# A change to a kernel

A Trainium2 kernel in raw Bass. Each change is traced through the code before it is run; then its result is given, and at the end why.

## The inputs

The reference program's inputs, by name, type and shape:

~~~text
x: float32 [16, 56, 128]
ctx_1024: float32 [16, 1500, 128]
mask_BxS2_bk0: bool [16, 1500]
mask_BxS_bk0: bool [16, 56]
g_xattn: float32 [2]
g_ffn: float32 [2]
L0_xattn_Wq: float32 [128, 1024]
L0_xattn_Wkv: float32 [128, 2048]
L0_xattn_Wout: float32 [1024, 128]
L0_xattn_bout: float32 [128]
L0_ffn_input_ids: int32 [2, 64]
L0_ffn_gate_w: float32 [16, 128]
L0_ffn_gate_b: float32 [16]
L0_ffn_w13: float32 [16, 128, 128]
L0_ffn_w2: float32 [16, 128, 64]
L0_ffn_w13_s: float32 [128, 128]
L0_ffn_w2_s: float32 [128, 64]
L1_xattn_Wq: float32 [128, 128]
L1_xattn_Wk: float32 [128, 128]
L1_xattn_Wv: float32 [128, 128]
L1_xattn_gru_wih: float32 [384, 128]
L1_xattn_gru_whh: float32 [384, 128]
L1_xattn_gru_bih: float32 [384]
L1_xattn_gru_bhh: float32 [384]
L1_xattn_slot_norm_w: float32 [128]
L1_xattn_input_norm_w: float32 [128]
L1_ffn_gate_w: float32 [128, 32]
L1_ffn_gate_b: float32 [32]
L1_ffn_w1: float32 [32, 128, 512]
L1_ffn_b1: float32 [32, 512]
L1_ffn_w2: float32 [32, 512, 128]
L1_ffn_b2: float32 [32, 128]
~~~

## The kernel

This version passes the check below. Parts that the changes do not touch are left out, as marked.

~~~python
from contextlib import ExitStack
import concourse.bass as bass
from concourse import mybir
F32 = mybir.dt.float32
BF16 = mybir.dt.bfloat16
I32 = mybir.dt.int32
U32 = mybir.dt.uint32
U8 = mybir.dt.uint8
ALU = mybir.AluOpType
ACT = mybir.ActivationFunctionType
AX = mybir.AxisListType
B, S, D, M = 16, 56, 128, 1500
T = B * S
HALF = T // 2
NT = T // 128
H, DH = 16, 64
QT = 128 // H
TILES = S // QT
BT = B * TILES
KB, KN = 4, M // 4
KP, KC = 125, 3
ITEMS = BT * KB
BIG = 1e30
NOTHING = BT
UNUSED = BT + 1
KEY_BUFS = 4
AHEAD = 2
E0, F0, TOP0, ROUTE = 16, 64, 4, 2.5
PAIRS = E0 // 2
PARTS = 96
CP, CC = 125, 12
GB = 8
GROUPS = B // GB
TWO = GB // 2
QS = 2 * S
ITERS = 3
STEPS = 4
TWO_HALVES = 2
CH = CC // 2
LOOK = 3
UNITS = TWO * ITERS
LAST = GROUPS * UNITS - 1
KW = 129
WIDE = 96
COL = 64
AW = CH * S + COL - S
E1, F1, TOP1, CAP = 32, 512, 2, 68
FC = F1 // 128
SLOTS = E1 * CAP
ST = SLOTS // 128
YC = (ST + 3) // 4
TRASH = SLOTS
EARLY = 8
ROW = D + 1
DEEP = 3
RESULTS = (4, 8, 12, 16, 20, 24, 28, 30, 32)
HIDDEN_BANK = (0, 1, 5)
XE_BANK = (4, 7, 4, 4, 4)
def build_program(nc, t):
    with ExitStack() as ctx:
        def sb(name, shape, dt=F32):
            return ctx.enter_context(nc.sbuf_tensor(name, shape, dt))
        def sem(name):
            return ctx.enter_context(nc.semaphore(name))
        mean_w = sb("mean_w", [128, 128])
        ones = sb("ones", [128, 128])
        ones_b = sb("ones_b", [128, 128], BF16)
        GI = sb("GI", [128, 2, 128])
        ident = GI[:, 1, :]
        before = sb("before", [128, 128])
# ... lines 71 to 76 left out
        gates = sb("gates", [128, 4])
        bout = sb("bout", [128, 1])
        xT = sb("xT", [128, T])
        xln = sb("xln", [128, T])
# ... lines 81 to 84 left out
        G = folded[:, 0:H * 128].rearrange("p (h j) -> p h j", h=H)
        MO = folded[:, H * 128:].rearrange("p (h j) -> p h j", h=H)
        MS = sb("MS", [128, 128])
# ... lines 88 to 133 left out
        ss = sb("ss", [QS, 2])
        rq = sb("rq", [QS, 2])
        minus_half = sb("minus_half", [QS, 1])
        eps_sum = sb("eps_sum", [QS, 1])
# ... lines 138 to 164 left out
        work = sb("work", [128, 4 * CC * S + 7 * HALF - 128])
# ... lines 166 to 168 left out
        def carve(n, where="region"):
            tile = {"region": region, "work": work, "early": early, "early_rest": early_rest}[where]
            used[where] += n
            assert used[where] <= tile.shape[1]
            return tile[:, used[where] - n:used[where]]
# ... lines 174 to 195 left out
        P = [carve(KN, "work") for _ in range(2)]
        PT = carve(KC * 128, "work").rearrange("p (c r) -> p c r", c=KC)
# ... lines 198 to 214 left out
        A_all = carve(8 * AW, "work")
        A = A_all.rearrange("p (e a h w) -> p e a h w", e=2, a=2, h=2)
        def shares_of(p, a, h):
            return A[:CP, p % 2, a, h, 0:CH * S].rearrange("p (c s) -> p c s", c=CH)
        UnN = carve(128, "work")
        pair_rows = ident[:, :].rearrange("p (i q) -> p i q", i=2)[:, :, 0:S]
        slots_x = carve(TWO * QS, "work").rearrange("p (a s) -> p a s", a=TWO)
        qT_all = carve(TWO * QS, "work")
        qT = qT_all.rearrange("p (a s) -> p a s", a=TWO)
        Un, rt, zt, nt, tmp = (carve(QS, "work") for _ in range(5))
        Pn = carve(128, "work")
        slot_sq = carve(2 * 128, "work").rearrange("p (a d) -> p a d", a=2)
        zero = carve(D, "work")
        nowhere = carve(ST, "work")
        late_w = region[:, :].rearrange("p (e c) -> p e c", c=2 * F1)
        xrow = folded[:, 0:TOP1 * NT * ROW].rearrange("p (k n d) -> p k n d", k=TOP1, n=NT)
        ysr = folded[:, TOP1 * NT * ROW:TOP1 * NT * ROW + SLOTS].rearrange("p (n d) -> p n d", n=ST)
        rtok = xln[:, :].rearrange("p (n d) -> p n d", n=NT)
        xeT = ln_tiles[:, 0:SLOTS + WIDE - CAP]
# ... lines 234 to 242 left out
        ps = ctx.enter_context(nc.psum_tensor("ps", [128, 8, 512], F32))
# ... lines 244 to 272 left out
        x_new = sem("x_new")
# ... lines 274 to 333 left out
        sl_ok = sem("sl_ok")
        q_proj = sem("q_proj")
        q_ss = sem("q_ss")
        q_eps = sem("q_eps")
# ... lines 338 to 358 left out
        gru_n = sem("gru_n")
        gru_new = sem("gru_new")
        gru_last = sem("gru_last")
# ... lines 362 to 384 left out
        def half(h):
            return slice(h * HALF, (h + 1) * HALF)
        def bcast(ap, n):
            return ap.unsqueeze(len(ap.shape)).to_broadcast([*ap.shape, n])
        def by_tile(ap):
            return ap.rearrange("p (b t q) -> p t b q", t=TILES, q=QT)
        def over_tiles(ap):
            return ap.unsqueeze(1).to_broadcast([ap.shape[0], NT, ap.shape[1]])
        def phases(eng, phase):
            for g in range(GROUPS):
                for c in (0, 1):
                    phase(g, c, g * UNITS + c)
                with eng.Fori(0, 2) as it:
                    for c in range(2, 6):
                        phase(g, c, eng.snap(it * TWO + (g * UNITS + c)))
                for c in (UNITS - 2, UNITS - 1):
                    phase(g, c, g * UNITS + c)
        def steps_ahead(g, c, m):
            over = (c + m // STEPS) // UNITS
            return (g + over, (c + m // STEPS) % TWO, m // STEPS, m % STEPS) if g + over < GROUPS else None
        def step_of(p, m):
            h, i = divmod(m, 2)
            return 2 * p + i, h, i
        def both(g, p, m):
            h = m // 2
            return slice(g * GB + 2 * p, g * GB + 2 * p + 2), slice(h * CH, (h + 1) * CH), h
        def cell_runs(g, c):
            return g > 0 or c > 0
        def cell_ends(g, c):
            return g > 0 or c > 1
        def leaves(c):
            return c < 2 or c >= UNITS - 2
        def renews(g, c):
            return c < UNITS - 2 or g + 1 < GROUPS
        def pair(g, p):
            return slice((g * TWO + p) * QS, (g * TWO + p + 1) * QS)
        def slot_tiles(g):
            return (RESULTS[g - 1] * CAP // 128 if g else 0), RESULTS[g] * CAP // 128
        def expert_rows_after(c):
            return 4 * c - 6
        @block.sync
        def _(sp):
            sp.dma_start(xT[:, :], t["xT"]).then_inc(ld_x, 16)
            def load_batch(dst, b, done):
                sp.dma_start(dst, t["ctx"][bass.ds(b, 1), :, :].rearrange("a p c -> (a p) c")).then_inc(done, 16)
# ... lines 430 to 457 left out
            def load_item(j, k):
                blk = sp.value_load(item_blk[0:1, bass.ds(j, 1)], min_val=0, max_val=B * KB - 1)
                sp.wait_ge(s_mm, j + 1)
                sp.dma_start(ictxT[k], t["ctxT_blk"][bass.ds(blk, 1), :, :].rearrange("a p c -> (a p) c")).then_inc(ld_itemT[k], 16)
                sp.dma_start(mask_row[k][0:1, 0:KN], t["kv_blk"][bass.ds(blk, 1), :]).then_inc(ld_itemT[k], 16)
# ... lines 463 to 469 left out
            for g in range(GROUPS):
# ... lines 471 to 477 left out
                for p in range(TWO):
# ... lines 479 to 482 left out
                    if g:
                        sp.wait_ge(u_mm, (g * UNITS - TWO + p + 1) * STEPS)
                    for s in (2 * p, 2 * p + 1):
                        sp.dma_start(keys_all[:, s * CC * KW:(s + 1) * CC * KW], t["ctx_wide"][g * GB + s]).then_inc(ld_keys[p], 16)
            sp.wait_ge(u_mm, GROUPS * UNITS * STEPS)
            for e in range(0, E1 - EARLY, 4):
                sp.dma_start(late_w[:, e:e + 4, :], t["w12"][:, EARLY + e:EARLY + e + 4, :]).then_inc(ld_late[e // 4], 16)
# ... lines 490 to 502 left out
        def _(gp):
            gp.memset(mean_w[:, :], 1.0 / D).then_inc(const, 1)
            gp.memset(ones[:, :], 1.0).then_inc(const, 1)
            gp.memset(ones_b[:, :], 1.0).then_inc(const, 1)
            gp.memset(eps_ln[:, :], 1e-5).then_inc(const, 1)
            gp.memset(eps_rms[:, :], 1e-6).then_inc(const, 1)
            gp.memset(minus_half[:, :], -0.5).then_inc(const, 1)
            gp.memset(eps_sum[:, :], 1e-6 * D).then_inc(const, 1)
            gp.memset(key_sel[:, :, :], 0.0).then_inc(const, 1)
            gp.memset(ident[:, :], 0.0).then_inc(const, 1)
# ... lines 513 to 558 left out
            def item_queries(j, k, loads):
                bt = gp.value_load(item_bt[0:1, bass.ds(j, 1)], min_val=0, max_val=BT)
                gp.wait_ge(ld_itemT[k], loads)
                gp.wait_ge(s_mm, j + 1)
                gp.tensor_copy(Qk[k].rearrange("p (h q) -> p h q", h=H), tilesT[:, :, bass.ds(bt * QT, QT)])
                gp.tensor_scalar(mask_b[k][0:1, 0:KN], mask_row[k][0:1, 0:KN], -1.0, BIG, ALU.add, ALU.mult).then_inc(q_tile, 1)
# ... lines 565 to 577 left out
            gp.wait_ge(pair_ok, 6)
            gp.wait_ge(x_new, 2)
            gp.memset(qT_all, 0.0).then_inc(q_pad, 1)
            gp.memset(A_all, 0.0).then_inc(a_pad, 1)
            gp.memset(zero, 0.0).then_inc(z_pad, 1)
            gp.iota(nowhere, pattern=[[1, ST]], base=TOP1 * T, channel_multiplier=ST,
                    allow_small_or_imprecise_dtypes=True).then_inc(z_pad, 1)
            gp.wait_ge(rk_sd, 1)
            def key_rms(g, p):
                gp.wait_ge(ld_keys[p], (g + 1) * 32)
                for s in (2 * p, 2 * p + 1):
                    gp.tensor_copy(keys[:, s, :, 128:KW], rms[:, g * GB + s, :].unsqueeze(2)).then_inc(key_col, 1)
            def slot_rms(x, a):
                gp.wait_ge(q_ss, x + 1)
                gp.tensor_tensor(ss[:, a:a + 1], ss[:, a:a + 1], eps_sum[:, :], ALU.add).then_inc(q_eps, 1)
                gp.wait_ge(q_eps, x + 1)
                gp.tensor_tensor(rq[:, a:a + 1], ss[:, a:a + 1], minus_half[:, :], ALU.pow).then_inc(q_pow, 1)
            for p in range(TWO):
                key_rms(0, p)
            gp.wait_ge(x_new, 4)
            gp.dma_start(early_w[:, :, :], t["w12"][:, 0:EARLY, :]).then_inc(ld_early, 16)
            def weights(g, p, v_, m):
                b, c, h = both(g, p, m)
                n = v_ * STEPS + m
                gp.wait_ge(a_rec, v_ * TWO_HALVES + (h + 1))
                gp.tensor_tensor(rs[:, :, c], rs[:, :, c], rkey[:, b, c], ALU.mult).then_inc(a_w, 1)
                gp.wait_ge(a_w, v_ * TWO_HALVES + (h + 1))
            def weigh(p, v_, m):
                s, h, a = step_of(p, m)
                c = slice(h * CH, (h + 1) * CH)
                gp.tensor_tensor(shares_of(p, a, h), shares_of(p, a, h), bcast(rs[:, a, c], S), ALU.mult).then_inc(a_att, 1)
            for x in range(2):
                slot_rms(x, x)
            def phase(g, c, v_):
                p = c % TWO
                weights(g, p, v_, 0)
                weigh(p, v_, 0)
                weigh(p, v_, 1)
                if renews(g, c):
                    slot_rms(v_ + 2, c % 2)
                weights(g, p, v_, 2)
                weigh(p, v_, 2)
                weigh(p, v_, 3)
                if c >= UNITS - 2 and g + 1 < GROUPS:
                    key_rms(g + 1, c - (UNITS - 2))
                if c < 2 and g:
                    key_rms(g, c + 2)
# ... lines 625 to 646 left out
        def _(act):
            def ln(k):
                for h in range(2):
                    act.wait_ge(ln_cent, 2 * k + h + 1)
                    act.activation(sq[:, half(h)], cen[:, half(h)], ACT.Square).then_inc(ln_sq, 1)
                act.wait_ge(ln_var, k + 1)
                act.activation(ln_s[:, :], ps[:, 2, 0:NT], ACT.Sqrt, bias=eps_ln[:, :]).then_inc(ln_sd, 1)
            act.wait_ge(const, CONSTS)
            ln(0)
            def squares(i, k, b):
                act.wait_ge(ld_mctx[k], i * 16 + 16)
                act.wait_ge(key_ss, b + 1)
                act.activation(msq[k % 2][:CP, :], mctx[k][:CP, :], ACT.Square).then_inc(key_sq, 1)
            for k in range(2):
                squares(0, k, k)
            for f in range(2):
                for q in range(4):
                    act.wait_ge(fold_mm, 4 * f + q + 1)
                    dst = (G, MO)[f].rearrange("p (m a) j -> p a m j", a=2)[:, q % 2, 4 * (q // 2):4 * (q // 2) + 4, :]
                    act.activation(dst, ps[:, 4 + q, :].rearrange("p (m j) -> p m j", m=4), ACT.Copy, scale=(DH ** -0.5 if f == 0 else 1.0)).then_inc(fold_ev, 1)
            def head_queries(b):
                for h in range(2):
                    act.wait_ge(qa_mm, b * 2 + (h + 1))
                    act.copy(tilesT[:, bass.ds(b, 1), half(h)], ps[:, h, 0:HALF].unsqueeze(1)).then_inc(qa_ev, 1)
# ... lines 671 to 678 left out
            act.wait_ge(ld_small, 16 * SMALL)
            act.activation(gates[:, :], gates_in[:, :], ACT.Tanh).then_inc(gates_ok, 1)
            def probabilities(j, k):
                act.wait_ge(m_neg, j + 1)
                act.activation(rescale[:, bass.ds(j, 1)], m_before[:, k:k + 1], ACT.Exp, bias=m_minus[:, k:k + 1])
                act.activation(P[k], ps[:, k, 0:KN], ACT.Exp, bias=m_minus[:, k:k + 1],
                               accum_out=l_block[:, bass.ds(j, 1)]).then_inc(p_exp, 1)
            def keep_result(j):
                dst = act.value_load(item_dst[0:1, bass.ds(j, 1)], min_val=0, max_val=UNUSED)
                act.wait_ge(ot_mm, j + 1)
                act.copy(tilesT[:, :, bass.ds(dst * QT, QT)], ps[:, 4, 0:128].rearrange("p (h q) -> p h q", h=H)).then_inc(ot_ev, 1)
            def load_rows(j, k):
                blk = act.value_load(item_blk[0:1, bass.ds(j, 1)], min_val=0, max_val=B * KB - 1)
                act.dma_start(ictx[k], t["ctx_blk"][bass.ds(blk, 1), :, :].rearrange("a p (c d) -> (a p) c d", c=KC)).then_inc(ld_item[k], 16)
# ... lines 693 to 718 left out
            act.wait_ge(g1_mm, 2)
            act.activation(GI[:, 0, :], ps[:, 6, 0:128], ACT.Copy, scale=wslot[:, 0:1]).then_inc(g1_ev, 1)
            act.copy(F1w[:, :], ps[:, 7, 0:3 * D]).then_inc(g1_ev, 1)
            ln(2)
            def exponentials(g, p, v_, m):
                s, h, a = step_of(p, m)
                b, n = g * GB + s, v_ * STEPS + m
                act.wait_ge(a_neg, v_ * TWO_HALVES + (h + 1))
                if not isinstance(n, int) or n >= 8:
                    act.wait_ge(u_mm, n - 7)
                for c in range(CH):
                    q = h * CH + c
                    i = act.activation(shares_of(p, a, h)[:, c, :], ps[:CP, 2 + 2 * h + a, c * S:(c + 1) * S], ACT.Exp,
                                       bias=nb[:, a, q:q + 1], scale=rkey[:, b, q:q + 1])
                i.then_inc(a_exp, 1)
            def gates_of(v):
                act.wait_ge(gate_mm, v + 1)
                act.activation(rt, ps[:, 0, 0:QS], ACT.Tanh, bias=hb[:, 0:1], scale=0.5).then_inc(gru_t, 1)
                act.activation(zt, ps[:, 0, QS:2 * QS], ACT.Tanh, bias=hb[:, 1:2], scale=0.5).then_inc(gru_t, 1)
            def candidate_of(v):
                act.wait_ge(gru_v, v * 2 + 2)
                act.activation(nt, tmp, ACT.Tanh, bias=bih[:, 2:3]).then_inc(gru_n, 1)
            def slot_sums(x, a):
                act.wait_ge(q_proj, x + 1)
                act.activation(slot_sq[:QS, a, :], ps[:QS, 7 - a, 128:256], ACT.Square, accum_out=ss[:, a:a + 1]).then_inc(q_ss, 1)
            act.wait_ge(a_pad, 1)
            for x in range(2):
                slot_sums(x, x)
            for m in range(LOOK):
                exponentials(0, 0, 0, m)
            def phase(g, c, v_):
                def exponentials_ahead(m):
                    to = steps_ahead(g, c, m)
                    if to:
                        exponentials(to[0], to[1], v_ + to[2], to[3])
                exponentials_ahead(3)
                if renews(g, c):
                    slot_sums(v_ + 2, c % 2)
                exponentials_ahead(4)
                if cell_runs(g, c):
                    gates_of(v_ - 1)
                exponentials_ahead(5)
                if cell_runs(g, c):
                    candidate_of(v_ - 1)
                exponentials_ahead(6)
            phases(act, phase)
            gates_of(LAST)
            candidate_of(LAST)
            ln(3)
            act.wait_ge(rt1, 3)
            act.activation(pr, lg, ACT.Exp).then_inc(rt1_exp, 1)
            for c in range(4):
                act.wait_ge(tok_mm, c + 1)
                j0, j1 = ((0, 4), (4, NT))[c % 2]
                src = ps[:, 4 + c, 0:(j1 - j0) * 128].rearrange("p (n d) -> p n d", d=D)
                if c < 2:
# ... lines 775 to 778 left out
            def expert_rows(c):
                w = min(512, SLOTS - 512 * c)
                act.wait_ge(xe_mm, c + 1)
                act.copy(xeT[:, 512 * c:512 * c + w], ps[:, XE_BANK[c], 0:w]).then_inc(xe_ev, 1)
            expert_rows(0)
            expert_rows(1)
            def slot_rows(g):
                j0, j1 = slot_tiles(g)
                act.wait_ge(yt_mm, g + 1)
                act.copy(ysr[:, j0:j1, :].rearrange("p n d -> p (n d)"), ps[:, 6 + g % 2, 0:(j1 - j0) * 128]).then_inc(yt_ev, 1)
# ... lines 789 to 801 left out
        def _(v):
            def ln(k):
                for h in range(2):
                    v.wait_ge(ln_mean, 2 * k + h + 1)
                    v.tensor_tensor(cen[:, half(h)], xT[:, half(h)], ps[:, h, 0:HALF], ALU.subtract).then_inc(ln_cent, 1)
                v.wait_ge(ln_sd, k + 1)
                v.reciprocal(ln_s[:, :], ln_s[:, :]).then_inc(ln_rec, 1)
                v.wait_ge(ln_rec, k + 1)
                diag = rstd.rearrange("p (n d) -> p n d", n=NT)
                for j0, j1 in ((0, 4), (4, NT)):
                    v.tensor_tensor(diag[:, j0:j1, :], ident[:, :].unsqueeze(1).to_broadcast([128, j1 - j0, 128]),
                                    bcast(ln_s[:, j0:j1], 128), ALU.mult).then_inc(ln_diag, 1)
                for h in range(2):
                    v.wait_ge(ln_bc, 2 * k + h + 1)
                    v.tensor_tensor(xln[:, half(h)], cen[:, half(h)], ps[:, h, 0:HALF], ALU.mult).then_inc(ln_out, 1)
            def chain(signal):
                count = [0]
                def step(ins, wait=True):
                    count[0] += 1
                    ins.then_inc(signal, 1)
                    if wait:
                        v.wait_ge(signal, count[0])
                step.count = count
                return step
# ... lines 826 to 835 left out
            def key_squares(b, k):
                v.wait_ge(key_sq, b + 1)
                v.tensor_reduce(sumsq[:, bass.ds(b, 1), :], msq[k][:CP, :].rearrange("p (a c d) -> p a c d", a=1, d=D),
                                AX.X, ALU.add).then_inc(key_ss, 1)
# ... lines 840 to 863 left out
            for b in range(KB):
                step(v.tensor_scalar(lists_w[:, b, 1:2], btidx[:, :], float(KB), float(b), ALU.mult, ALU.add), wait=False)
                step(v.tensor_scalar(lists_w[:, b, 3:4], bidx[:, :], -1.0, float(TILES), ALU.mult, ALU.add), wait=False)
                step(v.tensor_copy(first_w[:, b, :], firstc[:, b:b + 1].to_broadcast([BT, 128])), wait=False)
            step(v.scalar_tensor_tensor(btidx[:, :], btidx[:, :], float(TILES), bidx[:, :], ALU.mult, ALU.add))
            for b in range(KB):
# ... lines 870 to 900 left out
            def block_maximum(j, k):
                v.wait_ge(s_mm, j + 3)
                v.scalar_tensor_tensor(m_before[:, k:k + 1], m_run[:, :], not_first[:, bass.ds(j, 1)],
                                       first_neg[:, bass.ds(j, 1)], ALU.mult, ALU.add).then_inc(m_prev, 1)
                v.tensor_reduce(m_block[:, k:k + 1], ps[:, k, 0:KN], AX.X, ALU.max).then_inc(s_max, 1)
                v.wait_ge(m_prev, j + 1)
                v.wait_ge(s_max, j + 1)
                v.tensor_tensor(m_run[:, :], m_block[:, k:k + 1], m_before[:, k:k + 1], ALU.max).then_inc(m_new, 1)
                v.wait_ge(m_new, j + 1)
                v.tensor_scalar(m_minus[:, k:k + 1], m_run[:, :], -1.0, None, ALU.mult).then_inc(m_neg, 1)
            def accumulate(j):
                v.wait_ge(p_exp, j + 1)
                v.scalar_tensor_tensor(l_run[:, :], l_run[:, :], rescale[:, bass.ds(j, 1)], l_block[:, bass.ds(j, 1)],
                                       ALU.mult, ALU.add).then_inc(l_ok, 1)
                v.wait_ge(l_ok, j + 1)
                v.reciprocal(l_inv[:, :], l_run[:, :]).then_inc(rl_ok, 1)
                v.wait_ge(o_mm, j + 3)
                v.scalar_tensor_tensor(acc, acc, rescale[:, bass.ds(j, 1)], ps[:, 3, 0:128],
                                       ALU.mult, ALU.add).then_inc(acc_ok, 1)
                v.wait_ge(acc_ok, j + 1)
                v.wait_ge(rl_ok, j + 1)
                v.tensor_scalar(On, acc, l_inv[:, :], None, ALU.mult).then_inc(on_ok, 1)
# ... lines 923 to 1001 left out
            for h in range(2):
                v.scalar_tensor_tensor(xT[:, half(h)], ps[:, 4 + h, 0:HALF], gates[:, 2:3], xT[:, half(h)],
                                       ALU.mult, ALU.add).then_inc(x_new, 1)
            v.wait_ge(x_new, 4)
            ln(2)
            v.wait_ge(rk_ok, 1)
            v.wait_ge(ln_out, 6)
            v.wait_ge(hb_ok, 2)
            def maxima(p, v_, m):
                s, h, a = step_of(p, m)
                n = v_ * STEPS + m
                v.wait_ge(a_mm, n + 1)
                v.tensor_reduce(ps[:CP, 2 + 2 * h + a, 400:400 + CH],
                                ps[:CP, 2 + 2 * h + a, 0:CH * S].rearrange("p (c s) -> p c s", s=S),
                                AX.X, ALU.max).then_inc(a_max, 1)
            def negated(g, p, v_, m):
                b, c, h = both(g, p, m)
                v.wait_ge(a_max, v_ * STEPS + (m + 2))
                v.scalar_tensor_tensor(nb[:, :, c], ps[:CP, 2 + 2 * h:4 + 2 * h, 400:400 + CH], -1.0, rkey[:, b, c],
                                       ALU.mult, ALU.mult).then_inc(a_neg, 1)
            def sums(p, v_, m):
                s, h, a = step_of(p, m)
                n = v_ * STEPS + m
                c = slice(h * CH, (h + 1) * CH)
                v.wait_ge(a_exp, n + 1)
                v.tensor_reduce(sm[:, a, c], shares_of(p, a, h), AX.X, ALU.add).then_inc(a_sum, 1)
            def reciprocals(p, v_, m):
                b, c, h = both(0, p, m)
                n = v_ * STEPS + m
                v.wait_ge(a_sum, n + 2)
                if not isinstance(n, int) or n >= 4:
                    v.wait_ge(a_att, n - 2)
                v.reciprocal(rs[:, :, c], sm[:, :, c]).then_inc(a_rec, 1)
            def update(v_, bank):
                v.wait_ge(u_mm, (v_ + 1) * STEPS)
                v.tensor_scalar(zr[:, :], ps[:, bank, 128:KW], 1e-6, None, ALU.add).then_inc(z_add, 1)
                v.wait_ge(z_add, v_ + 1)
                v.reciprocal(zr[:, :], zr[:, :]).then_inc(z_rec, 1)
                v.wait_ge(z_rec, v_ + 1)
                v.tensor_scalar(UnN, ps[:, bank, 0:128], zr[:, :], None, ALU.mult).then_inc(un_ok, 1)
            def gru_inputs(v_):
                v.wait_ge(ut_mm, v_ + 1)
                v.tensor_scalar(Un, ps[:, 1, 0:QS], wkey[:, 0:1], None, ALU.mult).then_inc(u_ok, 1)
            def gru_candidate(v_):
                v.wait_ge(gru_t, v_ * 2 + 2)
                v.scalar_tensor_tensor(tmp, rt, 1.0, ps[:, 1, QS:2 * QS], ALU.add, ALU.mult).then_inc(gru_v, 1)
                v.wait_ge(gru_v, v_ * 2 + 1)
                v.scalar_tensor_tensor(tmp, tmp, 0.5, ps[:, 1, 0:QS], ALU.mult, ALU.add).then_inc(gru_v, 1)
            def gru_slots_new(v_, p, dst):
                v.wait_ge(gru_n, v_ + 1)
                v.tensor_tensor(rt, slots_x[:, p, :], nt, ALU.subtract).then_inc(gru_new, 1)
                v.wait_ge(gru_new, v_ * 2 + 1)
                v.scalar_tensor_tensor(rt, zt, 1.0, rt, ALU.add, ALU.mult).then_inc(gru_new, 1)
                v.wait_ge(gru_new, v_ * 2 + 2)
                return v.scalar_tensor_tensor(dst, rt, 0.5, nt, ALU.mult, ALU.add)
            def finish(v_, g, p):
                gru_slots_new(v_, p, tmp).then_inc(gru_last, 1)
                v.wait_ge(gru_last, g * TWO + p + 1)
                v.scalar_tensor_tensor(xT[:, pair(g, p)], tmp, gates[:, 1:2], xT[:, pair(g, p)], ALU.mult, ALU.add).then_inc(x_new, 1)
            def first_slots(g, p):
                v.tensor_copy(slots_x[:, p, :], xln[:, pair(g, p)]).then_inc(sl_ok, 1)
            def slot_norm(x, a):
                v.wait_ge(q_pow, x + 1)
                v.tensor_scalar(Pn[:QS, :], ps[:QS, 7 - a, 0:128], rq[:, a:a + 1], None, ALU.mult).then_inc(q_sn, 1)
            def queries(x, p, bank):
                v.wait_ge(q_mm, x + 1)
                v.tensor_scalar(qT[:, p, 0:QS], ps[:, bank, 256:256 + QS], wkey[:, 0:1], None, ALU.mult).then_inc(q_ok, 1)
            for x in range(2):
                first_slots(0, x)
            v.wait_ge(q_pad, 1)
            v.wait_ge(a_pad, 1)
            for x in range(2):
                slot_norm(x, x)
                queries(x, x, 6 + (x + 1) % 2)
            for m in (0, 2):
                maxima(0, 0, m)
                maxima(0, 0, m + 1)
                negated(0, 0, 0, m)
            sums(0, 0, 0)
            def phase(g, c, v_):
                old = (c - 2) % TWO
                p = c % TWO
                def maxima_ahead(m):
                    to = steps_ahead(g, c, m)
                    if to:
                        maxima(to[1], v_ + to[2], to[3])
                def negated_ahead(m):
                    to = steps_ahead(g, c, m)
                    if to:
                        negated(to[0], to[1], v_ + to[2], to[3])
                def sums_ahead(m):
                    to = steps_ahead(g, c, m)
                    if to:
                        sums(to[1], v_ + to[2], to[3])
                if (g, c) != (0, 0) and (c == 0 or renews(g, c - 1)):
                    queries(v_ + 1, (c + 1) % TWO, 6 + c % 2)
                sums_ahead(1)
                if cell_runs(g, c):
                    update(v_ - 1, 6 + (c + 1) % 2)
                reciprocals(p, v_, 0)
                if cell_ends(g, c):
                    if leaves(c):
                        finish(v_ - 2, g - (c < 2), old)
                    else:
                        gru_slots_new(v_ - 2, old, slots_x[:, old, :]).then_inc(sl_ok, 1)
                if leaves(c) and renews(g, c):
                    first_slots(g + (c >= 2), old)
                maxima_ahead(4)
                maxima_ahead(5)
                if cell_runs(g, c):
                    gru_inputs(v_ - 1)
                negated_ahead(4)
                sums_ahead(2)
                sums_ahead(3)
                reciprocals(p, v_, 2)
                if renews(g, c):
                    slot_norm(v_ + 2, c % 2)
                maxima_ahead(6)
                maxima_ahead(7)
                sums_ahead(4)
                if cell_runs(g, c):
                    gru_candidate(v_ - 1)
                negated_ahead(6)
            phases(v, phase)
            finish(LAST - 1, GROUPS - 1, TWO - 2)
            update(LAST, 6 + LAST % 2)
            gru_inputs(LAST)
            gru_candidate(LAST)
            finish(LAST, GROUPS - 1, TWO - 1)
            v.wait_ge(x_new, 4 + TWO * GROUPS)
            ln(3)
            step = chain(rt1)
            v.wait_ge(lg1_mm, 1)
            logits = ps[:, 0, 0:NT * E1].rearrange("p (n e) -> p n e", n=NT)
# ... lines 1136 to 1171 left out
            def results(g):
                e0, e1 = (RESULTS[g - 1] if g else 0), RESULTS[g]
                v.wait_ge(ye_mm, e1)
                v.tensor_tensor(ysT[:, e0 * CAP:e1 * CAP].rearrange("p (c n) -> p c n", n=CAP),
                                ps[:, 2 + g % 2, 0:(e1 - e0) * CAP].rearrange("p (c n) -> p c n", n=CAP),
                                bcast(b2T[:, e0:e1], CAP), ALU.add).then_inc(ye_ok, 1)
# ... lines 1178 to 1194 left out
        def _(pe):
            def keep_busy(n, x=xT[:, half(0)]):
                for _ in range(n):
                    pe.matmul(ps[:, 3, 0:x.shape[1]], mean_w[:, :], x, start=True, stop=True)
            def ln(k):
                for h in range(2):
                    if k:
                        pe.wait_ge(x_new, 4 + TWO * GROUPS if k == 3 else 2 * k - 1 + h)
                    pe.matmul(ps[:, h, 0:HALF], mean_w[:, :], xT[:, half(h)], start=True, stop=True).then_inc(ln_mean, 1)
                if k:
                    keep_busy(2)
                for j in range(NT):
                    pe.wait_ge(ln_sq, 2 * k + (1 if (j + 1) * 128 <= HALF else 2))
                    mm = pe.matmul(ps[:, 2, j:j + 1], sq[:, j * 128:(j + 1) * 128], mean_w[:, 0:1], start=True, stop=True)
                mm.then_inc(ln_var, 1)
                if k:
                    keep_busy(2)
                for h in range(2):
                    pe.wait_ge(ln_diag, 2 * k + h + 1)
                    pe.wait_ge(ln_cent, 2 * k + 2)
                    pe.matmul(ps[:, h, 0:HALF], ones[:, :], rstd[:, half(h)], start=True, stop=True).then_inc(ln_bc, 1)
            pe.wait_ge(const, CONSTS)
            pe.wait_ge(ld_x, 16)
# ... lines 1218 to 1231 left out
            for b in range(B):
                pe.wait_ge(key_add3, b + 2)
                pe.matmul(ps[:B, 3, 0:CC // 4 * 128], key_sel[:, b, :], padd[b % 2][:CP, :],
                          start=(b == 0), stop=(b == B - 1), skip_group_check=True).then_inc(key_sum, 1)
                for h in range(2):
                    if b:
# ... lines 1238 to 1261 left out
            def item_scores(j, k, loads):
                pe.wait_ge(ld_itemT[k], loads)
                pe.wait_ge(q_tile, j + 1)
                pe.matmul(ps[:, k, 0:KN], Qk[k], ictxT[k], start=True, stop=False)
                pe.matmul(ps[:, k, 0:KN], ones_b[0:1, :], mask_b[k][0:1, 0:KN], start=False, stop=True).then_inc(s_mm, 1)
            def transpose_result(j):
                pe.wait_ge(on_ok, j + 1)
                pe.wait_ge(ot_ev, j + 1)
                pe.matmul(ps[:, 4, 0:128], On, ident[:, :], start=True, stop=True).then_inc(ot_mm, 1)
# ... lines 1271 to 1312 left out
            def hidden(j):
                pair, h = divmod(j, 2)
                p = 128 if pair < PAIRS else F0
                if j >= 2:
                    pe.wait_ge(e0_up, j - 1)
                for g in range(2):
                    w = w13[:, g, pair * 2 * F0:(pair + 1) * 2 * F0] if pair < PAIRS else ws[:, g * F0:(g + 1) * F0]
                    mm = pe.matmul(ps[:p, 2 * (j % 2) + g, 0:HALF], w, xln[:, half(h)], start=True, stop=True)
                mm.then_inc(e0_mm, 1)
            def shares(j):
                pair, h = divmod(j, 2)
                if pair < PAIRS:
                    if j >= 2:
                        pe.wait_ge(e0_h, j - 1)
                    pe.matmul(ps[:, 6 + j % 2, 0:HALF], pair_sel[:PARTS, pair, :], combT[:PARTS, half(h)],
                              start=True, stop=True).then_inc(e0_share, 1)
# ... lines 1329 to 1341 left out
            def down(j):
                pair, h = divmod(j, 2)
                if pair < PAIRS:
                    pe.wait_ge(e0_h, j + 1)
                else:
                    pe.wait_ge(e0_up, j + 1)
                w, x = (w2p[:, pair, :], hh[j % 2]) if pair < PAIRS else (w2s[:, :], hh[j % 2][:F0, :])
                pe.matmul(ps[:, 4 + h, 0:HALF], w, x, start=(pair == 0), stop=(pair == PAIRS),
                          skip_group_check=True).then_inc(e0_y, 1)
            last = 2 * (PAIRS + 1)
            for j in range(last):
# ... lines 1353 to 1361 left out
            pe.wait_ge(g1_ev, 2)
            def by_columns(out, w, x, start=True, stop=True, **more):
                for r0, r1 in ((0, COL), (COL, w.shape[1])):
                    mm = pe.matmul(out[r0:r1], w[:, r0:r1], x, start=start, stop=stop, **more)
                return mm
            def scores(g, p, v_, m):
# ... lines 1368 to 1379 left out
                mm.then_inc(a_mm, 1)
            def update(g, p, v_, h, bank):
                pe.wait_ge(a_att, v_ * STEPS + (2 * h + 2))
                if h == 0:
                    pe.wait_ge(key_col, g * GB + 2 * p + 2)
                    if not isinstance(v_, int) or v_ >= 2:
                        pe.wait_ge(un_ok, v_ - 1)
                for c in range(CH):
                    for i in range(2):
                        mm = pe.matmul(ps[i * COL:(i + 1) * COL, bank, 0:KW], A[:CP, p % 2, i, h, c * S:c * S + COL],
                                       keys[:, 2 * p + i, h * CH + c, :],
                                       start=(h == 0 and c == 0), stop=(h == 1 and c == CH - 1), skip_group_check=True)
                mm.then_inc(u_mm, 2)
            def gru_start(v_, p):
                if not isinstance(v_, int) or v_ > 0:
                    pe.wait_ge(gru_v, v_ * 2)
                pe.wait_ge(un_ok, v_ + 1)
                by_columns(ps[:, 1, 0:QS], UnN, pair_rows)
                for gate in range(2):
                    by_columns(ps[:, 0, gate * QS:(gate + 1) * QS], whh[:, gate * D:(gate + 1) * D],
                               slots_x[:, p, :], start=(gate == 0), stop=False, skip_group_check=True)
                by_columns(ps[:, 1, QS:2 * QS], whh[:, 2 * D:3 * D], slots_x[:, p, :], stop=False, skip_group_check=True)
                by_columns(ps[:, 1, QS:2 * QS], bhn[:, :], ones[0:1, 0:QS], start=False, skip_group_check=True).then_inc(ut_mm, 1)
            def gru_gates(v_):
                pe.wait_ge(u_ok, v_ + 1)
                for gate in range(2):
                    by_columns(ps[:, 0, gate * QS:(gate + 1) * QS], F1w[:, gate * D:(gate + 1) * D], Un,
                               start=False, stop=True, skip_group_check=True)
                by_columns(ps[:, 1, 0:QS], F1w[:, 2 * D:3 * D], Un).then_inc(gate_mm, 1)
            def slot_proj(x, p, bank):
                pe.wait_ge(sl_ok, x + 1)
                if not isinstance(x, int) or x >= 3:
                    pe.wait_ge(un_ok, x - 2)
                if not isinstance(x, int) or x >= 2:
                    pe.wait_ge(q_ok, x - 1)
                by_columns(ps[:, bank, 0:256], slots_x[:, p, :], GI[:, :, :].rearrange("p a d -> p (a d)")).then_inc(q_proj, 1)
            def queries(x, bank):
                pe.wait_ge(q_sn, x + 1)
                by_columns(ps[:, bank, 256:256 + QS], Pn[:QS, :], ident[:QS, 0:QS]).then_inc(q_mm, 1)
            for x in range(2):
                slot_proj(x, x, 6 + (x + 1) % 2)
            keep_busy(2)
            for x in range(2):
                queries(x, 6 + (x + 1) % 2)
            for m in range(STEPS):
                scores(0, 0, 0, m)
            def phase(g, c, v_):
                def scores_ahead(m):
                    to = steps_ahead(g, c, m)
                    if to:
                        scores(to[0], to[1], v_ + to[2], to[3])
                scores_ahead(4)
                scores_ahead(5)
                if cell_runs(g, c):
                    gru_start(v_ - 1, (c - 1) % TWO)
                if renews(g, c):
                    slot_proj(v_ + 2, (c + 2) % TWO, 6 + (c + 1) % 2)
                scores_ahead(6)
                scores_ahead(7)
                if cell_runs(g, c):
                    gru_gates(v_ - 1)
                update(g, c % TWO, v_, 0, 6 + c % 2)
                if renews(g, c):
                    queries(v_ + 2, 6 + (c + 1) % 2)
                update(g, c % TWO, v_, 1, 6 + c % 2)
            phases(pe, phase)
            gru_start(LAST, TWO - 1)
            gru_gates(LAST)
            ln(3)
            pe.wait_ge(ln_out, 8)
            for j in range(NT):
                mm = pe.matmul(ps[:, 0, j * E1:(j + 1) * E1], xln[:, j * 128:(j + 1) * 128], gw1[:, :], start=True, stop=True)
            mm.then_inc(lg1_mm, 1)
            for c in range(4):
# ... lines 1454 to 1466 left out
            def expert_rows(c):
                pe.wait_ge(ld_xe[c // 2 and 1], 16)
                if c >= 2:
                    pe.wait_ge(xe_ev, c)
                for j in range(4 * c, min(4 * c + 4, ST)):
                    mm = pe.transpose(ps[:, XE_BANK[c], j % 4 * 128:(j % 4 + 1) * 128], xe[:, j, 0:D], ident[:, :])
                mm.then_inc(xe_mm, 1)
            expert_rows(0)
            expert_rows(1)
            def weights(e):
                return early_w[:, e, :] if e < EARLY else late_w[:, e - EARLY, :]
# ... lines 1478 to 1492 left out
            def result(e):
                g = next(g for g, e1 in enumerate(RESULTS) if e < e1)
                e0 = RESULTS[g - 1] if g else 0
                if e == e0 and g >= 2:
                    pe.wait_ge(ye_ok, g - 1)
                pe.wait_ge(h_ok, e + 1)
                for c in range(FC):
                    for r0 in (0, COL):
                        w0 = F1 + c * 128 + r0
                        mm = pe.matmul(ps[r0:r0 + COL, 2 + g % 2, (e - e0) * CAP:(e - e0) * CAP + WIDE], weights(e)[:, w0:w0 + COL],
                                       hT[e % DEEP][:, c * CAP:c * CAP + WIDE], start=(c == 0), stop=(c == FC - 1))
                mm.then_inc(ye_mm, 1)
            def slot_rows(g):
                pe.wait_ge(ye_ok, g + 1)
                if g >= 2:
                    pe.wait_ge(yt_ev, g - 1)
                j0, j1 = slot_tiles(g)
                for j in range(j0, j1):
                    mm = pe.transpose(ps[:, 6 + g % 2, (j - j0) * 128:(j - j0 + 1) * 128], ysT[:, j * 128:(j + 1) * 128], ident[:, :])
                mm.then_inc(yt_mm, 1)
# ... lines 1513 to 1524 left out
SMALL = 21
CONSTS = 28
PLAN_LISTS = 38
Y_KEEP = 4
def kernel(**inputs):
# ... lines 1530 to 1534 left out
    def heads(w):
        return w.T.reshape(H // 2, 2 * DH, D).transpose(1, 0, 2)
    def rows128(x):
        return np.pad(x, ((0, 0), (0, 128 - x.shape[1]), (0, 0)))
# ... lines 1539 to 1583 left out
    tensors = {k: nc.dram_tensor(f"in_{k}", v.shape, U8 if v.dtype == bool else _mybir.dt.from_np(v.dtype),
                                 kind="ExternalInput").ap()
               for k, v in arrays.items()}
    tensors["xe_scratch"] = nc.dram_tensor("xe_scratch", (SLOTS + TOP1 * T, ROW), _mybir.dt.float32).ap()
    tensors["ys_scratch"] = nc.dram_tensor("ys_scratch", (TOP1 * T + SLOTS, D), _mybir.dt.float32).ap()
    tensors["out"] = nc.dram_tensor("out_x", (T, D), _mybir.dt.float32, kind="ExternalOutput").ap()
# ... lines 1590 to 1593 left out
~~~

## The check

Each version is built for the chip and then run in the instruction-level simulator with its race detector on. The run must end, and the outputs must be finite and agree with the reference within bounds. A version can fail by a data race, a semaphore race, a deadlock, NaN or inf, wrong values, a read of memory that it has not written, or a refusal by the build. The simulator fills memory that was never written with NaN and refuses most reads of bytes that still belong to an earlier tile.

## Change 1, to the kernel above

~~~diff
--- before.py
+++ after.py
@@ -221,7 +221,7 @@
         slots_x = carve(TWO * QS, "work").rearrange("p (a s) -> p a s", a=TWO)
         qT_all = carve(TWO * QS, "work")
         qT = qT_all.rearrange("p (a s) -> p a s", a=TWO)
-        Un, rt, zt, nt, tmp = (carve(QS, "work") for _ in range(5))
+        Un, rt, zt, nt, tmp, dn = (carve(QS, "work") for _ in range(6))
         Pn = carve(128, "work")
         slot_sq = carve(2 * 128, "work").rearrange("p (a d) -> p a d", a=2)
         zero = carve(D, "work")
@@ -588,8 +588,6 @@
                 for s in (2 * p, 2 * p + 1):
                     gp.tensor_copy(keys[:, s, :, 128:KW], rms[:, g * GB + s, :].unsqueeze(2)).then_inc(key_col, 1)
             def slot_rms(x, a):
-                gp.wait_ge(q_ss, x + 1)
-                gp.tensor_tensor(ss[:, a:a + 1], ss[:, a:a + 1], eps_sum[:, :], ALU.add).then_inc(q_eps, 1)
                 gp.wait_ge(q_eps, x + 1)
                 gp.tensor_tensor(rq[:, a:a + 1], ss[:, a:a + 1], minus_half[:, :], ALU.pow).then_inc(q_pow, 1)
             for p in range(TWO):
@@ -606,10 +604,45 @@
                 s, h, a = step_of(p, m)
                 c = slice(h * CH, (h + 1) * CH)
                 gp.tensor_tensor(shares_of(p, a, h), shares_of(p, a, h), bcast(rs[:, a, c], S), ALU.mult).then_inc(a_att, 1)
+            def slot_squares(x, p):
+                if not isinstance(x, int) or x >= 2:
+                    gp.wait_ge(q_proj, x - 1)
+                gp.wait_ge(sl_ok, x + 1)
+                gp.tensor_tensor(slot_sq[:, p % 2, 0:QS], slots_x[:, p, :], slots_x[:, p, :], ALU.mult).then_inc(q_ss, 1)
+            def slots_new(v_, p, dst):
+                gp.wait_ge(gru_n, v_ + 1)
+                gp.tensor_tensor(dn, slots_x[:, p, :], nt, ALU.subtract).then_inc(gru_new, 1)
+                gp.tensor_scalar(zt, zt, 0.5, 0.5, ALU.mult, ALU.add).then_inc(gru_new, 1)
+                gp.wait_ge(gru_new, v_ * 3 + 2)
+                gp.tensor_tensor(dn, zt, dn, ALU.mult).then_inc(gru_new, 1)
+                gp.wait_ge(gru_new, v_ * 3 + 3)
+                return gp.tensor_tensor(dst, dn, nt, ALU.add)
+            def finish(v_, g, p):
+                n = g * TWO + p
+                gp.wait_ge(x_new, 4 + n)
+                slots_new(v_, p, dn).then_inc(gru_last, 1)
+                gp.wait_ge(gru_last, 2 * n + 1)
+                gp.tensor_tensor(dn, dn, gates[:, 1:2].to_broadcast([128, QS]), ALU.mult).then_inc(gru_last, 1)
+                gp.wait_ge(gru_last, 2 * n + 2)
+                gp.tensor_tensor(xT[:, pair(g, p)], dn, xT[:, pair(g, p)], ALU.add).then_inc(x_new, 1)
+            def first_slots(g, p):
+                gp.tensor_copy(slots_x[:, p, :], xln[:, pair(g, p)]).then_inc(sl_ok, 1)
+            for x in range(2):
+                slot_squares(x, x)
             for x in range(2):
                 slot_rms(x, x)
             def phase(g, c, v_):
                 p = c % TWO
+                old = (c - 2) % TWO
+                if cell_ends(g, c):
+                    if leaves(c):
+                        finish(v_ - 2, g - (c < 2), old)
+                    else:
+                        slots_new(v_ - 2, old, slots_x[:, old, :]).then_inc(sl_ok, 1)
+                if leaves(c) and renews(g, c):
+                    first_slots(g + (c >= 2), old)
+                if renews(g, c):
+                    slot_squares(v_ + 2, old)
                 weights(g, p, v_, 0)
                 weigh(p, v_, 0)
                 weigh(p, v_, 1)
@@ -731,19 +764,16 @@
                     i = act.activation(shares_of(p, a, h)[:, c, :], ps[:CP, 2 + 2 * h + a, c * S:(c + 1) * S], ACT.Exp,
                                        bias=nb[:, a, q:q + 1], scale=rkey[:, b, q:q + 1])
                 i.then_inc(a_exp, 1)
-            def gates_of(v):
+            def gates_of(v, old_slots):
+                if old_slots:
+                    act.wait_ge(*old_slots)
                 act.wait_ge(gate_mm, v + 1)
                 act.activation(rt, ps[:, 0, 0:QS], ACT.Tanh, bias=hb[:, 0:1], scale=0.5).then_inc(gru_t, 1)
                 act.activation(zt, ps[:, 0, QS:2 * QS], ACT.Tanh, bias=hb[:, 1:2], scale=0.5).then_inc(gru_t, 1)
             def candidate_of(v):
                 act.wait_ge(gru_v, v * 2 + 2)
                 act.activation(nt, tmp, ACT.Tanh, bias=bih[:, 2:3]).then_inc(gru_n, 1)
-            def slot_sums(x, a):
-                act.wait_ge(q_proj, x + 1)
-                act.activation(slot_sq[:QS, a, :], ps[:QS, 7 - a, 128:256], ACT.Square, accum_out=ss[:, a:a + 1]).then_inc(q_ss, 1)
             act.wait_ge(a_pad, 1)
-            for x in range(2):
-                slot_sums(x, x)
             for m in range(LOOK):
                 exponentials(0, 0, 0, m)
             def phase(g, c, v_):
@@ -752,17 +782,16 @@
                     if to:
                         exponentials(to[0], to[1], v_ + to[2], to[3])
                 exponentials_ahead(3)
-                if renews(g, c):
-                    slot_sums(v_ + 2, c % 2)
                 exponentials_ahead(4)
                 if cell_runs(g, c):
-                    gates_of(v_ - 1)
+                    n = (g - (c < 2)) * TWO + (c - 2) % TWO
+                    gates_of(v_ - 1, cell_ends(g, c) and ((gru_last, 2 * n + 1) if leaves(c) else (sl_ok, v_ + 3)))
                 exponentials_ahead(5)
                 if cell_runs(g, c):
                     candidate_of(v_ - 1)
                 exponentials_ahead(6)
             phases(act, phase)
-            gates_of(LAST)
+            gates_of(LAST, (gru_last, 2 * (GROUPS * TWO - 2) + 1))
             candidate_of(LAST)
             ln(3)
             act.wait_ge(rt1, 3)
@@ -1048,18 +1077,20 @@
                 v.wait_ge(gru_v, v_ * 2 + 1)
                 v.scalar_tensor_tensor(tmp, tmp, 0.5, ps[:, 1, 0:QS], ALU.mult, ALU.add).then_inc(gru_v, 1)
             def gru_slots_new(v_, p, dst):
+                before_it = 3 * (LAST - 1) + 2 * (v_ - (LAST - 1))
                 v.wait_ge(gru_n, v_ + 1)
                 v.tensor_tensor(rt, slots_x[:, p, :], nt, ALU.subtract).then_inc(gru_new, 1)
-                v.wait_ge(gru_new, v_ * 2 + 1)
+                v.wait_ge(gru_new, before_it + 1)
                 v.scalar_tensor_tensor(rt, zt, 1.0, rt, ALU.add, ALU.mult).then_inc(gru_new, 1)
-                v.wait_ge(gru_new, v_ * 2 + 2)
+                v.wait_ge(gru_new, before_it + 2)
                 return v.scalar_tensor_tensor(dst, rt, 0.5, nt, ALU.mult, ALU.add)
             def finish(v_, g, p):
                 gru_slots_new(v_, p, tmp).then_inc(gru_last, 1)
-                v.wait_ge(gru_last, g * TWO + p + 1)
+                v.wait_ge(gru_last, 2 * (GROUPS * TWO - 2) + v_ - (LAST - 1) + 1)
                 v.scalar_tensor_tensor(xT[:, pair(g, p)], tmp, gates[:, 1:2], xT[:, pair(g, p)], ALU.mult, ALU.add).then_inc(x_new, 1)
-            def first_slots(g, p):
-                v.tensor_copy(slots_x[:, p, :], xln[:, pair(g, p)]).then_inc(sl_ok, 1)
+            def slot_sums(x, a):
+                v.wait_ge(q_proj, x + 1)
+                v.tensor_tensor(ss[:, a:a + 1], ps[:QS, 7 - a, 128:129], eps_sum[:, :], ALU.add).then_inc(q_eps, 1)
             def slot_norm(x, a):
                 v.wait_ge(q_pow, x + 1)
                 v.tensor_scalar(Pn[:QS, :], ps[:QS, 7 - a, 0:128], rq[:, a:a + 1], None, ALU.mult).then_inc(q_sn, 1)
@@ -1067,9 +1098,11 @@
                 v.wait_ge(q_mm, x + 1)
                 v.tensor_scalar(qT[:, p, 0:QS], ps[:, bank, 256:256 + QS], wkey[:, 0:1], None, ALU.mult).then_inc(q_ok, 1)
             for x in range(2):
-                first_slots(0, x)
+                v.tensor_copy(slots_x[:, x, :], xln[:, pair(0, x)]).then_inc(sl_ok, 1)
             v.wait_ge(q_pad, 1)
             v.wait_ge(a_pad, 1)
+            for x in range(2):
+                slot_sums(x, x)
             for x in range(2):
                 slot_norm(x, x)
                 queries(x, x, 6 + (x + 1) % 2)
@@ -1079,7 +1112,6 @@
                 negated(0, 0, 0, m)
             sums(0, 0, 0)
             def phase(g, c, v_):
-                old = (c - 2) % TWO
                 p = c % TWO
                 def maxima_ahead(m):
                     to = steps_ahead(g, c, m)
@@ -1098,31 +1130,27 @@
                 sums_ahead(1)
                 if cell_runs(g, c):
                     update(v_ - 1, 6 + (c + 1) % 2)
+                maxima_ahead(4)
                 reciprocals(p, v_, 0)
-                if cell_ends(g, c):
-                    if leaves(c):
-                        finish(v_ - 2, g - (c < 2), old)
-                    else:
-                        gru_slots_new(v_ - 2, old, slots_x[:, old, :]).then_inc(sl_ok, 1)
-                if leaves(c) and renews(g, c):
-                    first_slots(g + (c >= 2), old)
-                maxima_ahead(4)
                 maxima_ahead(5)
+                negated_ahead(4)
+                sums_ahead(2)
                 if cell_runs(g, c):
                     gru_inputs(v_ - 1)
-                negated_ahead(4)
-                sums_ahead(2)
+                if renews(g, c):
+                    slot_sums(v_ + 2, c % 2)
                 sums_ahead(3)
                 reciprocals(p, v_, 2)
                 if renews(g, c):
                     slot_norm(v_ + 2, c % 2)
                 maxima_ahead(6)
                 maxima_ahead(7)
-                sums_ahead(4)
                 if cell_runs(g, c):
                     gru_candidate(v_ - 1)
                 negated_ahead(6)
+                sums_ahead(4)
             phases(v, phase)
+            v.wait_ge(x_new, 4 + TWO * GROUPS - 2)
             finish(LAST - 1, GROUPS - 1, TWO - 2)
             update(LAST, 6 + LAST % 2)
             gru_inputs(LAST)
@@ -1412,7 +1440,9 @@
                     pe.wait_ge(un_ok, x - 2)
                 if not isinstance(x, int) or x >= 2:
                     pe.wait_ge(q_ok, x - 1)
-                by_columns(ps[:, bank, 0:256], slots_x[:, p, :], GI[:, :, :].rearrange("p a d -> p (a d)")).then_inc(q_proj, 1)
+                by_columns(ps[:, bank, 0:128], slots_x[:, p, :], GI[:, 0, :], skip_group_check=True)
+                pe.wait_ge(q_ss, x + 1)
+                by_columns(ps[:, bank, 128:129], slot_sq[:, p % 2, 0:QS], ones[:, 0:1], skip_group_check=True).then_inc(q_proj, 1)
             def queries(x, bank):
                 pe.wait_ge(q_sn, x + 1)
                 by_columns(ps[:, bank, 256:256 + QS], Pn[:QS, :], ident[:QS, 0:QS]).then_inc(q_mm, 1)
@@ -1435,12 +1465,12 @@
                 if renews(g, c):
                     slot_proj(v_ + 2, (c + 2) % TWO, 6 + (c + 1) % 2)
                 scores_ahead(6)
-                scores_ahead(7)
                 if cell_runs(g, c):
                     gru_gates(v_ - 1)
-                update(g, c % TWO, v_, 0, 6 + c % 2)
+                scores_ahead(7)
                 if renews(g, c):
                     queries(v_ + 2, 6 + (c + 1) % 2)
+                update(g, c % TWO, v_, 0, 6 + c % 2)
                 update(g, c % TWO, v_, 1, 6 + c % 2)
             phases(pe, phase)
             gru_start(LAST, TWO - 1)
~~~

### Trace

1. The diff, hunk by hunk.
 - A sixth 112-column tile `dn` is carved from `work`; `Pn`, `slot_sq`, `zero`, `nowhere` move by 112.
 - `slot_rms` on gp loses the `q_ss` wait and the eps add.
 - gp gains `slot_squares`, `slots_new`, `finish`, `first_slots`, run at the head of each phase (`slots_x`, `dn`, `zt`, `xT`; `sl_ok`, `q_ss`, `gru_new`, `gru_last`, `x_new`).
 - act: `gates_of` takes an extra wait; `slot_sums` goes.
 - vector: `gru_slots_new`/`finish` renumbered for units 22 and 23 only; `slot_sums` reads PSUM column 128 and increments `q_eps`; the phase is reordered.
 - PE: `slot_proj` becomes a 128-column projection plus a one-column sum; `scores_ahead(7)` and `queries` move.

2. Constants: TWO=4, UNITS=12, GROUPS=2, LAST=23. Each group runs c=0,1, then a loop with c=2..5 twice, then 10,11. `leaves` and `renews` give the same answer for real c 6..9 as for 2..5, and `old` is taken mod 4.

3. Space. `work` has 4*672+3136-128=5696 columns. From `A_all` on, the printed carves are 2752+128+448+448+560+128+256+128+17=4865, now 4977. With the earlier printed 750+384 the sum would already exceed 5696 in the passing code, so the counter must be reset in the left-out lines 198 to 214. The full total cannot be formed.

4. `sl_ok` numbering. Vector gives 1 and 2. Phase v=0 has `first_slots(0, 2)` giving 3, v=1 gives 4, v=2 gives 5 by `slots_new(0, 0, ...)`. So phase v ends at v+3, which matches `(sl_ok, v_ + 3)`, PE's x+1 with x=v+2, and gp's own x+1. The first gp increment follows gp's wait for 2, so the two producers are ordered. `xln` is safe to read on gp, since vector copied it only after `ln_out` 6.

5. `gru_new`. gp makes three per unit for v=0..21, total 66; vector's `before_it` is 3*22=66 for unit 22 and 68 for 23. Does vector start early? `v.wait_ge(x_new, 4 + TWO * GROUPS - 2)` is 10, and gp's sixth finish gives the tenth `x_new`, after all gp increments.

6. `gru_last`. gp finishes n=0,1 (c=10,11), 2,3 (g=1, c=0,1), 4,5: twelve increments. Vector waits 2*6+0+1=13, then 14. act's final `gates_of` waits 13. Act's n at g=1, c=0 is 0*4+(-2)%4=2, gp's value. `x_new` 4+n serializes the finishes; ln(3) needs 12 = 4+6+2.

7. Can act overwrite `zt` or `nt` while gp reads them? `gates_of(v-1)` waits for the increment on the last op of `slots_new(v-2)`, either `sl_ok` v+3 or `gru_last` 2n+1. `nt` is written later on the same in-order engine. The gp rewrite of `zt` follows `gru_n`, which depends through `gru_v` on `gru_t`, so act's write has landed. Closed both ways.

8. Does vector overwrite `tmp` too early, now that its `gru_n` wait left the loop? `gru_candidate(v-1)` waits `gru_t` 2v, which act gives only after the wait of step 7, and that follows gp's `gru_n` v-1, the completion of the read of `tmp`. For v=1 there is no earlier user. `rt` is reused only after PE's wait `gru_v` 2(v-1).

9. GpSimd read-after-write on `dn`: each dependent op has a wait (v*3+2, v*3+3, 2n+1, 2n+2). The next unit's first write of `dn` comes after `slot_squares` waited for `sl_ok`, or after `x_new` 4+n. No PSUM operand reaches gp; `gates` is ready through `x_new` 4. The value n + (0.5*zt+0.5)*(slots-n) equals the old formula.

10. The sum of squares. `slot_sq` half p%2 is rewritten after `q_proj` x-1, so `slot_proj(x-2)` has read it. The one-column product with `ones` puts the sum over 128 features in 112 partitions; columns 0:128 hold completed data. A second `start=True` clears bits over the bank and not data, as the Trainium skill's PSUM page states, and nothing accumulates there. The bank is 6+(c+1)%2 = 7-c%2, the one vector reads. Its previous tenant, `update(v-1)`, is closed by `un_ok`, and the `queries` read by `q_ok`.

11. Is `ss` or `rq` overwritten early? Vector passed `q_pow` of x-2 in `slot_norm` before `slot_sums(x)`; gp writes `rq` only after `q_eps`, which follows the vector's read. `Pn` is reused after `q_mm` at the phase head.

12. PSUM conflict from moving `queries(v+2)` ahead of `update(v, 0)`? They use different banks. `update(v)` on bank 6+c%2 waits `a_att` 4v+2, which needs `a_rec` 2v+1, issued by vector after its `queries(v+1)` read there. Ordered.

13. Deadlock, phase v. gp's head needs `gru_n` v-1, from act in phase v-1, which needs vector's `gru_candidate(v-2)`; none needs gp's phase v. Vector: `maxima_ahead(4)` needs scores 4, which PE issues first. Part of `scores` is left out; its exponentials for steps 0 to 2 ran in phase v-1. `reciprocals` 0 needs `a_att` 4v-2, earlier. `gru_inputs` needs `un_ok` v, already given. `slot_sums` needs `slot_proj`, fed by gp's head. `sums_ahead(3)` needs act's first action. `slot_norm` needs gp's `slot_rms` after two weighs, fed by `reciprocals` 0. `maxima_ahead(7)` follows `gru_gates`, fed by `u_ok`. `gru_candidate` needs act's gates, which need `negated_ahead(4)`, earlier. PE's `queries` then gets `q_sn`. `exponentials` waits of n-7 reach at most 4v-1, met by `update(v-1)`.

14. The end: vector's finish of 22 needs `gru_n` 23 from act's phase 23 and `x_new` 10 from gp's phase 23; `gru_start(LAST)` then gets `un_ok` 24 from `update(LAST)`. No cycle. Prologue: vector copies slots, gp squares, PE projects, vector sums, gp powers, vector scales; each step has its producer earlier.

15. Vector reorder: `sums_ahead(4)` still follows 3, so `a_sum` counts hold; `negated_ahead(4)` writes `nb` after both maxima of that pair, whose scores should wait on the exponentials that read `nb` (partly left out).

16. Forecast: no fault found. The riskiest new access is gp's in-place rewrite of `zt` against act's next tanh, closed by `act.wait_ge(*old_slots)`. What remains open is the unseen `work` total and the unseen waits in `scores`.

Verdict before the run: it passes the check (chance of passing: 83 in 100).

### Result

The version passed the check. It also gave the right result on a Trainium2 chip.

## Why change 1 passed

A near version failed with a semaphore race:

~~~text
SemaphoreRace: DVE (I-4101) increments semaphore 235:gru_last from 12 to 13 and is not ordered after Pool (I-1104)'s wait for it >= 12, which can be met by Pool (I-1102) (incremented it to 12) and also by this update: on hardware the wait may pass after either.
~~~

From that version to this one:

~~~diff
--- before.py
+++ after.py
@@ -1151,4 +1151,5 @@
                 sums_ahead(4)
             phases(v, phase)
+            v.wait_ge(x_new, 4 + TWO * GROUPS - 2)
             finish(LAST - 1, GROUPS - 1, TWO - 2)
             update(LAST, 6 + LAST % 2)
~~~

The place most easily broken is the handover of `gru_last` from Pool to the vector engine. Pool's `finish` raises it twice for each of n=0 to 5, so its last unit takes it to 11 and 12. Before its last `xT` addition Pool holds `gp.wait_ge(gru_last, 2 * n + 2)`, which is 12 at n=5. Vector's own `finish` for unit 22 then raises it to 13.

Without the added line, the printed path reaches only 11. Vector waits for `gru_n` 23, and act produces that after `gates_of(22, ...)` has waited for `gru_last` 2*5+1=11. Pool's increment to 12 and its wait for 12 come later, so vector's increment is ordered after neither of them. The message says exactly this: DVE raises `gru_last` "from 12 to 13 and is not ordered after Pool (I-1104)'s wait for it >= 12".

The two versions differ only by `v.wait_ge(x_new, 4 + TWO * GROUPS - 2)`, which waits for 10. The tenth `x_new` comes from Pool's `xT` addition, which stands after the wait for 12, so 13 cannot precede that wait. The deciding rule, that a wait must not be satisfiable by either of two unordered increments, comes from the message.

The trace in hindsight. Step 5 decided it: it found that `v.wait_ge(x_new, ...)` is 10 and that Pool's sixth finish supplies it. It used the line for `gru_new`, though, where act's wait for `gru_last` 11 already orders the 66 increments. Step 6 counted 12 and 13 but did not ask whether vector's 13 could meet Pool's wait for 12, and step 16 named `zt` as the main risk.

Step 4 is false in "So phase v ends at v+3": phases 22 and 23 do not raise `sl_ok`, which stays at 24; act waits on `gru_last` there.

Steps 3, 13 and 15 touched left-out lines. The pass settles the `work` space and the hidden `scores` waits for the simulator; the chip run shows a right result.

To carry over. When a semaphore's increments pass from one engine to another, check that the new producer's first increment is ordered after the old producer's last wait on it or after the increments which that wait counts, not merely after an earlier count.
